# Tail of the edge-MLP row copy shared between two engines, and a reordered last chunk in the attention pass

A Trainium2 kernel in raw Bass, reviewed for correctness before it was run.

## The reference

~~~python
import numpy as np
import jax
import jax.numpy as jnp
def _softmax(x, axis=-1):
    return jax.nn.softmax(x, axis=axis)
def _gelu(x):
    return jax.nn.gelu(x, approximate=True)
def _silu(x):
    return jax.nn.silu(x)
def _sigmoid(x):
    return jax.nn.sigmoid(x)
def _layernorm(x, axis=-1, eps=1e-05):
    m = jnp.mean(x, axis=axis, keepdims=True)
    v = jnp.var(x, axis=axis, keepdims=True)
    return (x - m) / jnp.sqrt(v + eps)
def _scatter_add(tgt, idx, src, axis=0):
    return tgt.at[idx].add(src)
def _segment_sum(src, seg, n):
    return jax.ops.segment_sum(src, seg, n)
kernel_name = 'mk_gnn_preln_d2_gnn_r8_333e82'
def setup_inputs(seed: int=0):
    np.random.seed(seed)
    _w = jnp.asarray
    def _rec_inputs():
        import jax
        import jax.numpy as jnp
        _gk = jax.random.key(seed)
        x = -0.000202 + 1 * jax.random.normal(jax.random.fold_in(_gk, 1), (12500, 64), jnp.float32)
        _s = jax.random.randint(jax.random.fold_in(_gk, 2), (200000,), 0, 12500, jnp.int32)
        _d = jax.random.randint(jax.random.fold_in(_gk, 3), (200000,), 0, 12500, jnp.int32)
        _loop = jnp.arange(12500, dtype=jnp.int32)
        src = jnp.concatenate([_s, _d, _loop])
        dst = jnp.concatenate([_d, _s, _loop])
        _o = jnp.argsort(dst, stable=True)
        src = src[_o]
        dst = dst[_o]
        edge_attr_64 = -8.47137e-05 + 0.99988 * jax.random.normal(jax.random.fold_in(_gk, 12), (412500, 64), jnp.float32)
        return (x, src, dst, edge_attr_64)
    x, src, dst, edge_attr_64 = _rec_inputs()
    def _L0_gnn_setup():
        import jax, jax.numpy as jnp
        import numpy as np
        D = 64
        N_ATOMS = 12500
        N_BONDS = 187500
        def _gated_mlp(x, W1, b1, W2, b2, G1, g1, G2, g2):
            h = jax.nn.silu(x @ W1 + b1)
            h = jax.nn.silu(h @ W2 + b2)
            g = jax.nn.silu(x @ G1 + g1)
            g = jax.nn.sigmoid(g @ G2 + g2)
            return h * g
        key = jax.random.key(seed)
        ks = jax.random.split(key, 8)
        s = 1.0 / np.sqrt(D)
        return {'atom_features': jax.random.normal(ks[0], (N_ATOMS, D), jnp.float32), 'bond_features': jax.random.normal(ks[1], (N_BONDS, D), jnp.float32), 'W1': jax.random.normal(ks[2], (D, D), jnp.float32) * s, 'b1': jnp.zeros((D,), jnp.float32), 'W2': jax.random.normal(ks[3], (D, D), jnp.float32) * s, 'b2': jnp.zeros((D,), jnp.float32), 'G1': jax.random.normal(ks[4], (D, D), jnp.float32) * s, 'g1': jnp.zeros((D,), jnp.float32), 'G2': jax.random.normal(ks[5], (D, D), jnp.float32) * s, 'g2': jnp.zeros((D,), jnp.float32), 'bond_atom_indices': jax.random.randint(ks[6], (N_BONDS, 2), 0, N_ATOMS, jnp.int32)}
    _L0_gnn_all = _L0_gnn_setup()
    _L0_gnn_in = {k: v for k, v in _L0_gnn_all.items() if k in ('W1', 'b1', 'W2', 'b2', 'G1', 'g1', 'G2', 'g2')}
    del _L0_gnn_all
    def _L1_gnn_setup():
        import jax, jax.numpy as jnp
        import numpy as np
        N_NODES = 12500
        N_EDGES = 200000
        EMBED_DIM = 64
        NUM_HEADS = 4
        HEAD_DIM = EMBED_DIM // NUM_HEADS
        def mish(x):
            return x * jnp.tanh(jax.nn.softplus(x))
        key = jax.random.key(seed)
        ks = jax.random.split(key, 8)
        x = jax.random.normal(ks[0], (N_NODES, EMBED_DIM), dtype=jnp.float32)
        senders = jax.random.randint(ks[1], (N_EDGES,), 0, N_NODES, dtype=jnp.int32)
        receivers = jax.random.randint(ks[2], (N_EDGES,), 0, N_NODES, dtype=jnp.int32)
        sc = 1.0 / np.sqrt(EMBED_DIM)
        Ws = jax.random.normal(ks[3], (EMBED_DIM, NUM_HEADS, HEAD_DIM), dtype=jnp.float32) * sc
        bs = jnp.zeros((NUM_HEADS, HEAD_DIM), dtype=jnp.float32)
        Wr = jax.random.normal(ks[4], (EMBED_DIM, NUM_HEADS, HEAD_DIM), dtype=jnp.float32) * sc
        br = jnp.zeros((NUM_HEADS, HEAD_DIM), dtype=jnp.float32)
        aw = jax.random.normal(ks[5], (HEAD_DIM,), dtype=jnp.float32) * (1.0 / np.sqrt(HEAD_DIM))
        ab = jnp.zeros((1,), dtype=jnp.float32)
        return {'x': x, 'Ws': Ws, 'bs': bs, 'Wr': Wr, 'br': br, 'aw': aw, 'ab': ab, 'senders': senders, 'receivers': receivers}
    _L1_gnn_all = _L1_gnn_setup()
    _L1_gnn_in = {k: v for k, v in _L1_gnn_all.items() if k in ('Ws', 'bs', 'Wr', 'br', 'aw', 'ab')}
    del _L1_gnn_all
    return {'x': x, 'src': src, 'dst': dst, 'edge_attr_64': edge_attr_64, 'L0_gnn_W1': _L0_gnn_in['W1'], 'L0_gnn_b1': _L0_gnn_in['b1'], 'L0_gnn_W2': _L0_gnn_in['W2'], 'L0_gnn_b2': _L0_gnn_in['b2'], 'L0_gnn_G1': _L0_gnn_in['G1'], 'L0_gnn_g1': _L0_gnn_in['g1'], 'L0_gnn_G2': _L0_gnn_in['G2'], 'L0_gnn_g2': _L0_gnn_in['g2'], 'L1_gnn_Ws': _L1_gnn_in['Ws'], 'L1_gnn_bs': _L1_gnn_in['bs'], 'L1_gnn_Wr': _L1_gnn_in['Wr'], 'L1_gnn_br': _L1_gnn_in['br'], 'L1_gnn_aw': _L1_gnn_in['aw'], 'L1_gnn_ab': _L1_gnn_in['ab']}
def reference(x, src, dst, edge_attr_64, L0_gnn_W1, L0_gnn_b1, L0_gnn_W2, L0_gnn_b2, L0_gnn_G1, L0_gnn_g1, L0_gnn_G2, L0_gnn_g2, L1_gnn_Ws, L1_gnn_bs, L1_gnn_Wr, L1_gnn_br, L1_gnn_aw, L1_gnn_ab):
    import jax
    import jax.numpy as jnp
    def _L0_gnn_ref(atom_features, bond_features, W1, b1, W2, b2, G1, g1, G2, g2, bond_atom_indices):
        import jax, jax.numpy as jnp
        import numpy as np
        D = 64
        N_ATOMS = 12500
        N_BONDS = 187500
        def _gated_mlp(x, W1, b1, W2, b2, G1, g1, G2, g2):
            h = jax.nn.silu(x @ W1 + b1)
            h = jax.nn.silu(h @ W2 + b2)
            g = jax.nn.silu(x @ G1 + g1)
            g = jax.nn.sigmoid(g @ G2 + g2)
            return h * g
        messages = _gated_mlp(bond_features, W1, b1, W2, b2, G1, g1, G2, g2)
        recv = bond_atom_indices[:, 1]
        summed = jax.ops.segment_sum(messages, recv, num_segments=atom_features.shape[0])
        return atom_features + summed
    def _L1_gnn_ref(x, Ws, bs, Wr, br, aw, ab, senders, receivers):
        import jax, jax.numpy as jnp
        import numpy as np
        N_NODES = 12500
        N_EDGES = 200000
        EMBED_DIM = 64
        NUM_HEADS = 4
        HEAD_DIM = EMBED_DIM // NUM_HEADS
        def mish(x):
            return x * jnp.tanh(jax.nn.softplus(x))
        n = x.shape[0]
        s_proj = jnp.einsum('nf,fhd->nhd', x, Ws) + bs
        r_proj = jnp.einsum('nf,fhd->nhd', x, Wr) + br
        se = s_proj[senders]
        re = r_proj[receivers]
        logits = jnp.einsum('ehd,d->eh', mish(se + re), aw) + ab[0]
        lmax = jax.ops.segment_max(logits, receivers, num_segments=n)
        ex = jnp.exp(logits - lmax[receivers])
        denom = jax.ops.segment_sum(ex, receivers, num_segments=n)
        alpha = ex / denom[receivers]
        out = jax.ops.segment_sum(alpha[..., None] * se, receivers, num_segments=n)
        return out.reshape(n, -1)
    edge_index_t = jnp.stack([src, dst], axis=1)
    h = jnp.maximum(_layernorm(x, axis=-1), 0.0)
    x = x + _L0_gnn_ref(h, edge_attr_64, L0_gnn_W1, L0_gnn_b1, L0_gnn_W2, L0_gnn_b2, L0_gnn_G1, L0_gnn_g1, L0_gnn_G2, L0_gnn_g2, edge_index_t)
    h = jnp.maximum(_layernorm(x, axis=-1), 0.0)
    x = x + _L1_gnn_ref(h, L1_gnn_Ws, L1_gnn_bs, L1_gnn_Wr, L1_gnn_br, L1_gnn_aw, L1_gnn_ab, src, dst)
    return x
_drawn_inputs = setup_inputs
def setup_inputs(seed=0):
    import zlib
    import numpy as np
    out = dict(_drawn_inputs(seed))
    spreads = {'L0_gnn_b1': (0.0, 0.1),
     'L0_gnn_b2': (0.0, 0.1),
     'L0_gnn_g1': (0.0, 0.33),
     'L0_gnn_g2': (0.0, 0.1),
     'L1_gnn_bs': (0.0, 0.314),
     'L1_gnn_br': (0.0, 2.0)}
    factors = {'L1_gnn_Wr': 8.0, 'L1_gnn_aw': 5.338}
    for name, (base, spread) in spreads.items():
        noise = np.random.default_rng([zlib.crc32(name.encode()), seed]).standard_normal(out[name].shape)
        drawn = base * np.exp(spread * noise) if base else spread * noise
        out[name] = jnp.asarray(drawn.astype(out[name].dtype))
    for name, factor in factors.items():
        out[name] = (out[name] * factor).astype(out[name].dtype)
    return out
~~~

## The kernel before

This version passed the check below.

Parts that the change does not touch are left out, as marked.

~~~python
import concourse.bass as bass
from concourse import mybir
from contextlib import ExitStack
f32 = mybir.dt.float32
bf16 = mybir.dt.bfloat16
i32 = mybir.dt.int32
ALU = mybir.AluOpType
ACT = mybir.ActivationFunctionType
AX = mybir.AxisListType.X
P = 128
N = 12500
F = 64
E = 412500
H = 4
HD = F // H
T = 30
CH = -(-E // (T * P))
RUN = CH * T
LAST = (E - (P - 1) * RUN) // T
G = 5
TG = T // G
PAIRS = TG // 2
GC = PAIRS * P
NG = CH * G
QF = T * F
NP, NJ = 125, 100
JB = 10
NS = NJ // JB
SB, SL = 750, 550
NC = CH - 2
ROW = F + 2 * H
BIG = 1e30
EPS = 1e-5
def wait(eng, sem, value):
    if isinstance(value, int) and value <= 0:
        return
    eng.wait_ge(sem, value)
# ... lines 38 to 44 left out
def last_run_split(view, run_rows):
    body = view[0:(P - 1) * RUN]
    tail = view[(P - 1) * RUN:E]
    if run_rows:
        return (body.rearrange("(p c k) f -> p c (k f)", p=P - 1, c=CH),
                tail.rearrange("(c k) f -> c (k f)", k=T))
    return body.rearrange("(p c k) -> p c k", p=P - 1, c=CH), tail.rearrange("(c k) -> c k", k=T)
def load_chunk(sp, buf, split, chunk, tail_chunk, sem):
    body, tail = split
# ... lines 54 to 56 left out
def edge_mlp(nc, R, A, D):
    with ExitStack() as ctx:
        def sb(name, shape, dt=f32):
            return ctx.enter_context(nc.sbuf_tensor(name, shape, dt))
        def sem(name):
            return ctx.enter_context(nc.semaphore(name))
# ... lines 63 to 76 left out
        keepf = [sb(f"keepf{b}", [P, F, T]) for b in range(2)]
        sums = [sb(f"sums{b}", [P, F, T]) for b in range(2)]
        rows = [sb(f"rows{b}", [P, T, F]) for b in range(2)]
        junk1 = sb("junk1", [P, SB], bf16)
        junk2 = sb("junk2", [P, SL], bf16)
# ... lines 82 to 87 left out
        tr_ps = [ctx.enter_context(nc.psum_tensor(f"tr_ps{b}", [P, 512], f32)) for b in range(2)]
        h_ps = ctx.enter_context(nc.psum_tensor("h_ps", [P, 2, 512], f32))
        o_ps = [ctx.enter_context(nc.psum_tensor(f"o_ps{b}", [P, 2, 512], f32)) for b in range(2)]
# ... lines 91 to 104 left out
        edges_t_ready = sem("edges_t_ready")
        h_ready = sem("h_ready")
        hidden_ready = sem("hidden_ready")
        o_ready = sem("o_ready")
        biased = sem("biased")
        gated = sem("gated")
        msg_ready = sem("msg_ready")
        carried = sem("carried")
        scanned = sem("scanned")
        turn = sem("turn")
        keepf_ready = sem("keepf_ready")
        keepf_zeroed = sem("keepf_zeroed")
        state_ready = sem("state_ready")
        rows_ready = sem("rows_ready")
        stored = [sem(f"stored{b}") for b in range(2)]
        chain = sem("chain")
        counted1 = sem("counted1")
        counted2 = sem("counted2")
        block_known = sem("block_known")
        block_in = [sem(f"block_in{b}") for b in range(2)]
        block = ctx.enter_context(nc.Block())
        split = last_run_split(A["edge_attr_64"], True)
        sums_d = D["sums"][0:P * RUN, :].rearrange("(p c k) f -> p c (k f)", p=P, c=CH)
        HALF = CH // 2
        AHEAD = 3
        PIECES = 4
        WEIGHTS = 10
        def row(ap):
            return ap.rearrange("(a n) -> a n", a=1)
        dst = A["dst"]
        @block.sync
        def _(sp):
            def load(i, b, tail):
                load_chunk(sp, edges[b], split, i * 2 + b, tail, loaded[b])
            def store(c, b):
                sp.wait_ge(rows_ready, c + 1)
                sp.dma_start(sums_d[:, bass.ds(c, 1), :], rows[b][:, :, :].rearrange("p k f -> p (k f)").unsqueeze(1)).then_inc(stored[b], 16)
            def body(i, padded=False, first=False, last=False):
                for b in range(2):
                    if not last:
                        sp.wait_ge(transposed, (i * 2 + b + 1) * G)
                        load(i + 1, b, LAST - 1 if padded else (i + 1) * 2 + b)
                    if not (first and b == 0):
                        store(i * 2 + b - 1, 1 - b)
            one = dict(allow_slow_non_contiguous=True)
            load(0, 0, 0)
            sp.dma_start(sample[:, :], dst.rearrange("(p a k) -> p a k", p=NP, k=SL)[:, :, 0], **one).then_inc(sample_in, 16)
            sp.wait_ge(padded, 2)
            dst_body, dst_tail = dst[0:(P - 1) * RUN].rearrange("(p k) -> p k", k=RUN), dst[(P - 1) * RUN:E]
            sp.dma_start(dsti[0:112, :], dst_body[0:112, :]).then_inc(dst_in, 16)
            sp.dma_start(dsti[112:P - 1, :], dst_body[112:P - 1, :]).then_inc(dst_in, 16)
            sp.dma_start(dsti[P - 1:P, 0:LAST * T], dst_tail.rearrange("(a k) -> a k", a=1)).then_inc(dst_in, 16)
            sp.dma_start(near[1:P, 0:1], dst_body[:, RUN - 1:RUN], **one).then_inc(dst_in, 16)
            sp.dma_start(near[0:P - 2, 1:2], dst_body[1:, 0:1], **one).then_inc(dst_in, 16)
            sp.dma_start(near[P - 2:P - 1, 1:2], dst_tail[0:1].rearrange("(a k) -> a k", a=1)).then_inc(dst_in, 16)
            load(0, 1, 1)
            sp.wait_ge(sample_in, 16)
            sp.dma_start(D["samples"].rearrange("(p a) -> p a", p=NP), sample[:, :]).then_inc(sample_out, 16)
            sp.wait_ge(sample_out, 16)
            sp.dma_start(samples[:, :], row(D["samples"]).to_broadcast([P, SB])).then_inc(samples_in, 16)
            body(0, first=True)
            with sp.Fori(1, LAST // 2 - 1) as i:
                body(i)
            with sp.Fori(LAST // 2 - 1, HALF - 1) as i:
                body(i, padded=True)
            body(HALF - 1, last=True)
            store(CH - 1, 1)
            for b in range(2):
                sp.wait_ge(stored[b], 16 * HALF)
        @block.tensor
        def _(pe):
            def transpose(i, s):
                i, s = i + s // (2 * G), s % (2 * G)
                b, g = s // G, s % G
                if g == 0:
                    pe.wait_ge(loaded[b], i * 48 + 48)
                for j in range(PAIRS):
                    at = (g * TG + 2 * j) * F
                    last = nc.tensor.transpose(tr_ps[s % 2][:, j * P:(j + 1) * P], edges[b][:, at:at + 2 * F], R["ident"][:, :])
                last.then_inc(transposed, 1)
            def layer1(i, s):
                n = i * 2 * G + s
                pe.wait_ge(edges_t_ready, n + 1)
                wait(pe, hidden_ready, n)
                for a in range(2):
                    half = slice(F * a, F * a + F)
                    last = nc.tensor.matmul(h_ps[:, a, 0:GC], R["w1g1"][half, :], edges_t[s % 2][half, :], start=True, stop=True)
                last.then_inc(h_ready, 1)
            def layer2(i, s):
                n = i * 2 * G + s
                pe.wait_ge(hidden_ready, n + 1)
                wait(pe, gated, 2 * (n - 1))
                out, hid = o_ps[s % 2], hidden[s % 2]
# ... lines 198 to 204 left out
            def body(i, last=False):
                for s in range(2 * G):
                    if not (last and s + 1 >= 2 * G):
                        layer1(i + (s + 1) // (2 * G), (s + 1) % (2 * G))
                    if not (last and s + AHEAD >= 2 * G):
                        transpose(i, s + AHEAD)
                    layer2(i, s)
# ... lines 212 to 217 left out
            body(0)
            with pe.Fori(1, HALF - 1) as i:
                body(i)
            body(HALF - 1, last=True)
        @block.scalar
        def _(act):
# ... lines 224 to 235 left out
            def body(i, first=False, last=False):
                for s in range(2 * G):
                    if not (last and s + 1 >= 2 * G):
                        hid(i + (s + 1) // (2 * G), (s + 1) % (2 * G))
                    if not (first and s == 0):
                        outs(i + (s - 1) // (2 * G), (s - 1) % (2 * G))
            for k in range(2):
                rows_k = slice(F * k, F * k + F)
                act.dma_start(R["w1g1"][rows_k, 0:F], A["L0_gnn_W1"]).then_inc(weights_in, 16)
                act.dma_start(R["w1g1"][rows_k, F:2 * F], A["L0_gnn_G1"]).then_inc(weights_in, 16)
            act.dma_start(R["b1g1"][0:F, :], A["L0_gnn_b1"].rearrange("(p a) -> p a", a=1), allow_slow_non_contiguous=True).then_inc(weights_in, 16)
            act.dma_start(R["b1g1"][F:2 * F, :], A["L0_gnn_g1"].rearrange("(p a) -> p a", a=1), allow_slow_non_contiguous=True).then_inc(weights_in, 16)
            act.wait_ge(diag_zeroed, 1)
            act.dma_start(R["w2g2"][0:F, 0:F], A["L0_gnn_W2"]).then_inc(weights_in, 16)
            act.dma_start(R["w2g2"][F:2 * F, F:2 * F], A["L0_gnn_G2"]).then_inc(weights_in, 16)
            act.dma_start(R["b2g2"][:, 0:F], row(A["L0_gnn_b2"]).to_broadcast([P, F])).then_inc(weights_in, 16)
            act.dma_start(R["b2g2"][:, F:2 * F], row(A["L0_gnn_g2"]).to_broadcast([P, F])).then_inc(weights_in, 16)
            act.dma_start(R["wsr"][:, 0:F], A["L1_gnn_Ws"].rearrange("f h d -> f (h d)")).then_inc(later_in, 16)
            act.dma_start(R["wsr"][:, F:2 * F], A["L1_gnn_Wr"].rearrange("f h d -> f (h d)")).then_inc(later_in, 16)
            act.dma_start(R["bsr"][:, 0:F], row(A["L1_gnn_bs"].rearrange("h d -> (h d)")).to_broadcast([P, F])).then_inc(later_in, 16)
            act.dma_start(R["bsr"][:, F:2 * F], row(A["L1_gnn_br"].rearrange("h d -> (h d)")).to_broadcast([P, F])).then_inc(later_in, 16)
            for h in range(H):
                act.dma_start(R["aw"][:, h * HD:(h + 1) * HD], row(A["L1_gnn_aw"]).to_broadcast([P, HD])).then_inc(later_in, 16)
            act.dma_start(R["ab"][:, :], row(A["L1_gnn_ab"]).to_broadcast([P, 1])).then_inc(later_in, 16)
            act.wait_ge(weights_in, 16 * WEIGHTS)
            hid(0, 0)
            body(0, first=True)
            with act.Fori(1, HALF - 1) as i:
                body(i)
            body(HALF - 1, last=True)
            outs(HALF - 1, 2 * G - 1)
            act.wait_ge(later_in, 16 * 9)
        @block.vector
        def _(dve):
            def copy_t(i, s):
                n = i * 2 * G + s
                dve.wait_ge(transposed, n + 1)
                nc.vector.tensor_copy(edges_t[s % 2][:, :], tr_ps[s % 2][:, 0:GC]).then_inc(edges_t_ready, 1)
            def add_bias(i, s):
                dve.wait_ge(o_ready, i * 2 * G + s + 1)
                o = o_ps[s % 2][:, :, 0:GC].rearrange("p k (m c) -> p k m c", c=P)
                bias = R["b2g2"][:, :].unsqueeze(1).unsqueeze(1).to_broadcast([P, 2, PAIRS, P])
                nc.vector.tensor_tensor(o, o, bias, ALU.add).then_inc(biased, 1)
            def product(i, s):
                n = i * 2 * G + s
                b, g = s // G, s % G
                dve.wait_ge(gated, 2 * (n + 1))
                if g == 0:
                    wait(dve, scanned, (i * 2 + b - 1) * PIECES)
                out = msg[b][:, :, g * TG:(g + 1) * TG].rearrange("p f t -> p t f")
                nc.vector.scalar_tensor_tensor(out, gate[s % 2][:, :, :], 1.0, value[s % 2][:, :, :], ALU.add, ALU.mult)\
                    .then_inc(msg_ready, 1)
            def carry(c, b):
                dve.wait_ge(msg_ready, (c + 1) * G)
                wait(dve, scanned, c * PIECES)
                nc.vector.scalar_tensor_tensor(msg[b][:, :, 0], sums[1 - b][:, :, T - 1], R["keep"][:, bass.ds(c * T, 1)],
                                               msg[b][:, :, 0], ALU.mult, ALU.add).then_inc(carried, 1)
            def scan(c, b, k):
                if k == 0:
                    dve.wait_ge(keepf_zeroed, 2)
                    dve.wait_ge(carried, c + 1)
                    dve.wait_ge(keepf_ready, c + 1)
                    wait(dve, rows_ready, c - 1)
                fs = slice(k * F // PIECES, (k + 1) * F // PIECES)
                flat = [x[:, fs, :].rearrange("p f t -> p (f t)") for x in (sums[b], keepf[b], msg[b])]
                nc.vector.tensor_tensor_scan(flat[0], flat[1], flat[2], 0.0, ALU.mult, ALU.add).then_inc(scanned, 1)
            def find_block(i, b):
                q = i * 2 + b
# ... lines 304 to 314 left out
            def body(i, first=False, last=False):
                for s in range(2 * G):
                    if s % G == 2:
                        if not first:
                            find_edge(i - 1, s // G)
                        if not last:
                            find_block(i, s // G)
                    if not (last and s + AHEAD >= 2 * G):
                        copy_t(i + (s + AHEAD) // (2 * G), (s + AHEAD) % (2 * G))
                    add_bias(i, s)
                    if not (first and s == 0):
                        product(i + (s - 1) // (2 * G), (s - 1) % (2 * G))
                    b, g = s // G, s % G
                    if g > 0 and not (first and b == 0):
                        c = i * 2 + b - 1
                        if g == 1:
# ... lines 331 to 335 left out
            do = Order(dve, init)
            do(nc.vector.memset(sums[1][:, :, T - 1], 0.0))
            do(nc.vector.memset(R["keep"][:, 0:1], 0.0))
            dve.wait_ge(iotas, 2)
# ... lines 340 to 353 left out
            body(0, first=True)
            with dve.Fori(1, HALF - 1) as i:
                body(i)
            body(HALF - 1, last=True)
            product(HALF - 1, 2 * G - 1)
            carry(CH - 1, 1)
            for k in range(PIECES):
                scan(CH - 1, 1, k)
            dve.wait_ge(scanned, CH * PIECES)
            nc.vector.tensor_copy(R["state"][:, 0:F], sums[1][:, :, T - 1]).then_inc(state_ready, 1)
            dve.wait_ge(counted2, NC)
            do = Order(dve, chain)
# ... lines 366 to 380 left out
            do(nc.vector.tensor_tensor(R["mend"][:, :], fx[:, 0:1], fx[:, 2:3], ALU.add))
        @block.gpsimd
        def _(pool):
            def spread_keep(c, b):
                src = R["keep"][:, bass.ds(c * T + 1, T - 1)].unsqueeze(1).to_broadcast([P, F, T - 1])
                pool.sem_inc(turn, 1)
                nc.gpsimd.tensor_copy(keepf[b][:, :, 1:T], src).then_inc(keepf_ready, 1)
            def to_rows(i, b, first=False):
                c = i * 2 + b
                if not first:
                    pool.wait_ge(stored[b], i * 16)
                pool.wait_ge(scanned, (c + 1) * PIECES)
                pool.sem_inc(turn, 1)
                nc.gpsimd.tensor_copy(rows[b][:, :, :], sums[b][:, :, :].rearrange("p f t -> p t f")).then_inc(rows_ready, 1)
            def fetch_block(q, b):
                pool.wait_ge(block_known, q + 1)
                pool.sem_inc(turn, 1)
                pool.indirect_dma_start(out=block_of[b][:, :], out_offset=None, in_=A["dst"].rearrange("(a k) -> a k", k=SL),
                                        in_offset=bass.IndirectOffsetOnAxis(ap=block_id[b][:, :], axis=0)).then_inc(block_in[b], 16)
            nc.gpsimd.memset(R["ident"][:, :], 0.0).then_inc(ident_steps, 1)
            nc.gpsimd.iota(nidi[:, :], pattern=[[1, NC]], base=-1, channel_multiplier=NJ).then_inc(iotas, 1)
            nc.gpsimd.iota(pidi[:, :], pattern=[[1, 1]], base=0, channel_multiplier=1).then_inc(iotas, 1)
            pool.wait_ge(ident_steps, 1)
            nc.gpsimd.affine_select(out=R["ident"][:, :], in_=R["ident"][:, :], compare_op=ALU.not_equal, fill=1.0,
                                    base=0, pattern=[[-1, P]], channel_multiplier=1).then_inc(ident_steps, 1)
            for b in range(2):
                nc.gpsimd.memset(keepf[b][:, :, 0:1], 0.0).then_inc(keepf_zeroed, 1)
            pool.wait_ge(keep_ready, 1)
            spread_keep(0, 0)
            spread_keep(1, 1)
            for b in range(2):
                fetch_block(b, b)
                to_rows(0, b, first=True)
                spread_keep(2 + b, b)
            with pool.Fori(1, HALF - 1) as i:
                for b in range(2):
                    fetch_block(i * 2 + b, b)
                    to_rows(i, b)
                    spread_keep(i * 2 + b + 2, b)
            for b in range(2):
                to_rows(HALF - 1, b)
def update_nodes(nc, R, A, D):
    with ExitStack() as ctx:
        def sb(name, shape, dt=f32):
            return ctx.enter_context(nc.sbuf_tensor(name, shape, dt))
        def ps(name, shape):
            return ctx.enter_context(nc.psum_tensor(name, shape, f32))
        def sem(name):
            return ctx.enter_context(nc.semaphore(name))
        onw = sb("onw", [P, F])
        whl = sb("whl", [P, F])
        whl_t = sb("whl_t", [F, P])
        cin_t = sb("cin_t", [F, P + 1])
        got = sb("got", [P, F])
        half = sb("half", [NP, NJ])
        ends = [sb(f"ends{b}", [NP, JB], i32) for b in range(2)]
        starts = [sb(f"starts{b}", [NP, JB], i32) for b in range(2)]
        x = [sb(f"x_tile{b}", [NP, JB, F]) for b in range(2)]
        agg = [sb(f"agg{b}", [NP, JB, F]) for b in range(2)]
        xc = sb("xc", [NP, JB, F])
        sq = sb("sq", [NP, JB, F])
        st = sb("st", [NP, JB])
        std = sb("std", [NP, JB])
        epst = sb("epst", [NP, 1])
        hh = sb("hh", [NP, JB, F])
        hT = sb("hT", [F, JB, NP])
        sr = [sb(f"sr{b}", [NP, JB, 2 * F]) for b in range(2)]
# ... lines 448 to 478 left out
        block = ctx.enter_context(nc.Block())
        sums_d = D["sums"]
        x_v = A["x"].rearrange("(p j) f -> p j f", p=NP)
        s_tab = D["s_proj"].rearrange("(p j) f -> p j f", p=NP)
        r_tab = D["r_proj"].rearrange("(p j) f -> p j f", p=NP)
        HALF = NS // 2
        @block.sync
        def _(sp):
# ... lines 487 to 503 left out
            for b in range(2):
                sp.wait_ge(base_ready, b + 1)
                load_x(2 + b, b)
            with sp.Fori(0, HALF - 2) as i:
                tables(i)
            tables(HALF - 2, more=False)
            tables(HALF - 1, more=False)
            sp.wait_ge(src_in, 48)
            for b in range(2):
                sp.wait_ge(tabled[b], 32 * HALF)
        @block.gpsimd
        def _(pool):
            at = lambda ap: bass.IndirectOffsetOnAxis(ap=ap, axis=0)
# ... lines 517 to 531 left out
            for k in range(3):
                gather(k, k % 2)
            with pool.Fori(0, HALF - 2) as i:
                for b in range(2):
                    scatter(i * 2 + b, b)
# ... lines 537 to 541 left out
            for b in range(2):
                pool.wait_ge(scattered[b], 16 * JB * HALF)
        @block.tensor
        def _(pe):
# ... lines 546 to 565 left out
        def _(act):
# ... lines 567 to 569 left out
            def step(k, more=True):
# ... lines 571 to 574 left out
                for q, w in enumerate((4, 4, 2)):
                    nc.scalar.activation(hT[:, 4 * q:4 * q + w, :], hT_ps[:, q, 0:w * NP].rearrange("f (j n) -> f j n", n=NP), ACT.Copy)\
                        .then_inc(hT_part, 1)
                act.wait_ge(hT_part, k * 3 + 3)
# ... lines 579 to 587 left out
        def _(dve):
# ... lines 589 to 618 left out
            def step(i, b, count, first=False, last=False):
# ... lines 620 to 625 left out
                do(nc.vector.tensor_tensor(base, base, agg[b][:, :, :], ALU.add))
                if not last:
                    stage(k + 2, b)
                normalize(do, base, var_h, std_h, k)
                nc.vector.tensor_scalar(hh[:, :, :], xc[:, :, :], 0.0, None, ALU.max).then_inc(h_ready, 1)
                if not last:
                    dve.wait_ge(h_ready, k + 1)
                    first_part(do, i + 1, b)
                if not first:
                    dve.wait_ge(scattered[b], i * 16 * JB)
                    dve.wait_ge(tabled[b], i * 32)
# ... lines 637 to 643 left out
            STEP = 19
# ... lines 645 to 650 left out
            for b in range(2):
                step(0, b, done + b * STEP, first=True)
            with dve.Fori(1, HALF - 1) as i:
                for b in range(2):
                    step(i, b, i * (2 * STEP) + (done + b * STEP))
            for b in range(2):
                step(HALF - 1, b, done + (NS - 2) * STEP + 12 * b, last=True)
def attention(nc, R, A, D):
    with ExitStack() as ctx:
        def sb(name, shape, dt=f32):
            return ctx.enter_context(nc.sbuf_tensor(name, shape, dt))
        def sem(name):
            return ctx.enter_context(nc.semaphore(name))
        U = 4
# ... lines 665 to 684 left out
        heads = sb("heads", [P, F])
        rows = [sb(f"arows{b}", [P, T, ROW]) for b in range(2)]
        heads_in = sem("heads_in")
        heads_out = sem("heads_out")
# ... lines 689 to 708 left out
        summed = sem("summed")
        rows_ready = sem("rows_ready")
        stored = [sem(f"astored{b}") for b in range(2)]
        block = ctx.enter_context(nc.Block())
        NI = CH // U
        rs_d = D["sums"][0:P * RUN, :].rearrange("(p c k) f -> p c (k f)", p=P, c=CH)
        st_d = D["states"][0:P * RUN, :].rearrange("(p c k) f -> p c (k f)", p=P, c=CH)
        @block.sync
        def _(sp):
            def load(c, b):
                sp.dma_start(rs[b][:, :, :].rearrange("p k f -> p (k f)").unsqueeze(1), rs_d[:, bass.ds(c, 1), :]).then_inc(rs_in[b], 16)
            def store(c, b):
                sp.wait_ge(rows_ready, (c + 1) * 3)
                sp.dma_start(st_d[:, bass.ds(c, 1), :], rows[b][:, :, :].rearrange("p k f -> p (k f)").unsqueeze(1)).then_inc(stored[b], 16)
            def body(i, first=False, last=False):
                for u in range(U):
                    c = i * U + u
                    if not (last and u + 2 >= U):
                        sp.wait_ge(rnew_ready, c + 1)
                        load(c + 2, u % 2)
                    if not (first and u == 0):
                        store(c - 1, 1 - u % 2)
            sp.wait_ge(heads_in, 16)
            sp.dma_start(D["sums"][0:P * RUN, :].rearrange("(p k) f -> p k f", p=P)[:, 0:1, :], heads[:, :].unsqueeze(1)).then_inc(heads_out, 16)
            load(1, 1)
            sp.wait_ge(heads_out, 16)
# ... lines 735 to 738 left out
            body(NI - 1, last=True)
            store(CH - 1, 1)
            for b in range(2):
                sp.wait_ge(stored[b], 16 * CH // 2)
        @block.gpsimd
        def _(pool):
            def gather(i, u, first=False):
                c = i * U + u
                if not first:
                    pool.wait_ge(se_used, c - U + 1)
                    pool.wait_ge(idx_ready, c - U + 1)
# ... lines 750 to 764 left out
        def _(act):
            def spread(c, b):
                src = R["keep"][:, bass.ds(c * T + 1, T - 1)].unsqueeze(1).to_broadcast([P, F, T - 1])
                nc.scalar.activation(keepf[b][:, :, 1:T], src, ACT.Copy).then_inc(keepf_ready, 1)
            def index(c, u):
                nc.scalar.activation(idx[u][:, :], R["src"][:, bass.ds(c * T, T)], ACT.Copy).then_inc(idx_ready, 1)
            def body(i, first=False, last=False):
                for u in range(U):
# ... lines 773 to 779 left out
                    nc.scalar.activation(t2[:, :, :], t1[:, :, :], ACT.Tanh).then_inc(tanh_ready, 1)
                    if not (last and u + 2 >= U):
                        wait(act, held, c + 1)
                        spread(c + 2, b)
                    if not last:
                        act.wait_ge(gathered[u], i * 16 * T + 16 * T)
                        index(c + U, u)
# ... lines 787 to 789 left out
                    nc.scalar.activation(decf[:, :, 1:T].rearrange("p (h d) t -> p h d t", h=H),
                                         dec[:, :, 1:T].unsqueeze(2).to_broadcast([P, H, HD, T - 1]), ACT.Copy).then_inc(decf_ready, 1)
                    act.wait_ge(summed, (c + 1) * 2)
                    if not (first and u < 2):
                        act.wait_ge(stored[b], (i * (U // 2) + u // 2) * 16)
                    nc.scalar.activation(rows[b][:, :, 0:F], num[:, :, :].rearrange("p f t -> p t f"), ACT.Copy).then_inc(rows_ready, 1)
                    nc.scalar.activation(rows[b][:, :, F:F + H], den[:, :, 1:T + 1].rearrange("p h t -> p t h"), ACT.Copy).then_inc(rows_ready, 1)
                    nc.scalar.activation(rows[b][:, :, F + H:ROW], mx[:, :, 1:T + 1].rearrange("p h t -> p t h"), ACT.Copy).then_inc(rows_ready, 1)
            act.wait_ge(inited, 7)
            for b in range(2):
# ... lines 800 to 805 left out
        def _(dve):
            flat = lambda x: x.rearrange("p f t -> p (f t)")
            STEP = 19
            def edge_inputs(i, u):
                i, u = i + u // U, u % U
                c, b = i * U + u, u % 2
                kp = R["keep"][:, bass.ds(c * T, T)].unsqueeze(1).to_broadcast([P, F, T])
                dve.wait_ge(rs_in[b], (i * (U // 2) + u // 2) * 16 + 16)
                nc.vector.scalar_tensor_tensor(rnew[:, :, :], kp, 1.0, rs[b][:, :, :].rearrange("p k f -> p f k"),
                                               ALU.subtract, ALU.mult).then_inc(rnew_ready, 1)
                dve.wait_ge(rnew_ready, c + 1)
                wait(dve, held, c)
                nc.vector.scalar_tensor_tensor(rnew[:, :, 0], rneg[:, :, T - 1], R["keep"][:, bass.ds(c * T, 1)], rnew[:, :, 0],
                                               ALU.mult, ALU.add).then_inc(carried, 1)
                dve.wait_ge(carried, c + 1)
                dve.wait_ge(keepf_ready, c + 1)
                nc.vector.tensor_tensor_scan(flat(rneg[:, :, :]), flat(keepf[b][:, :, :]), flat(rnew[:, :, :]), 0.0, ALU.mult, ALU.add)\
                    .then_inc(held, 1)
                dve.wait_ge(held, c + 1)
                dve.wait_ge(gathered[u], i * 16 * T + 16 * T)
                nc.vector.tensor_tensor(z[b][:, :, :], se[u][:, :, :].rearrange("p k f -> p f k"), rneg[:, :, :], ALU.subtract)\
                    .then_inc(z_ready, 1)
            def body(i, last=False):
                for u in range(U):
                    c, b = i * U + u, u % 2
                    do = Order(dve, chain, c * STEP)
                    dve.wait_ge(expz_ready, c + 1)
                    nc.vector.tensor_scalar(t1[:, :, :], t1[:, :, :], 2.0 ** 60, None, ALU.min).then_inc(bounded, 1)
                    if not (last and u + 1 >= U):
                        edge_inputs(i, u + 1)
                    kp = R["keep"][:, bass.ds(c * T, T)]
                    do(nc.vector.tensor_scalar(kneg[:, :], kp, -1.0, BIG, ALU.add, ALU.mult))
                    dve.wait_ge(tanh_ready, c + 1)
                    do(nc.vector.tensor_tensor(t2[:, :, :], z[b][:, :, :], t2[:, :, :], ALU.mult))
                    do(nc.vector.tensor_tensor(t2[:, :, :], t2[:, :, :], R["aw"][:, :].unsqueeze(2).to_broadcast([P, F, T]), ALU.mult))
                    do(nc.vector.tensor_reduce(lg[:, :, :], t2[:, :, :].rearrange("p (h d) t -> p h t d", h=H), AX, ALU.add))
                    do(nc.vector.tensor_scalar(lg[:, :, :], lg[:, :, :], R["ab"][:, :], None, ALU.add))
                    wait(dve, rows_ready, c * 3)
                    for h in range(H):
                        do(nc.vector.tensor_tensor_scan(mx[:, h, 1:T + 1], kneg[:, :], lg[:, h, :], mx[:, h, 0:1], ALU.add, ALU.max))
                    do(nc.vector.tensor_tensor(exin[:, 0, :, :], mx[:, :, 0:T], mx[:, :, 1:T + 1], ALU.subtract))
                    do(nc.vector.tensor_scalar(exin[:, 0, :, :], exin[:, 0, :, :], 0.0, None, ALU.min))
                    nc.vector.tensor_tensor(exin[:, 1, :, :], lg[:, :, :], mx[:, :, 1:T + 1], ALU.subtract).then_inc(exin_ready, 1)
                    do(nc.vector.tensor_copy(mx[:, :, 0], mx[:, :, T]))
                    dve.wait_ge(ex_ready, c + 1)
                    nc.vector.tensor_tensor(dec[:, :, :], ex[:, 0, :, :], kp.unsqueeze(1).to_broadcast([P, H, T]), ALU.mult).then_inc(dec_ready, 1)
                    nc.vector.tensor_tensor(wse[:, :, :].rearrange("p (h d) t -> p h d t", h=H),
                                            se[u][:, :, :].rearrange("p k (h d) -> p h d k", h=H),
                                            ex[:, 1, :, :].unsqueeze(2).to_broadcast([P, H, HD, T]), ALU.mult).then_inc(se_used, 1)
                    dve.wait_ge(dec_ready, c + 1)
                    for h in range(H):
                        do(nc.vector.tensor_tensor_scan(den[:, h, 1:T + 1], dec[:, h, :], ex[:, 1, h, :], den[:, h, 0:1], ALU.mult, ALU.add))
                    do(nc.vector.tensor_copy(den[:, :, 0], den[:, :, T]))
                    do(nc.vector.tensor_tensor(tmp[:, :].rearrange("p (h d) -> p h d", h=H), num[:, :, T - 1].rearrange("p (h d) -> p h d", h=H),
                                               dec[:, :, 0:1].to_broadcast([P, H, HD]), ALU.mult))
                    dve.wait_ge(se_used, c + 1)
                    do(nc.vector.tensor_tensor(wse[:, :, 0], wse[:, :, 0], tmp[:, :], ALU.add))
                    dve.wait_ge(decf_ready, c + 1)
                    nc.vector.tensor_tensor_scan(flat(num[:, :, :]), flat(decf[:, :, :]), flat(wse[:, :, :]), 0.0, ALU.mult, ALU.add)\
                        .then_inc(summed, 1)
                    dve.wait_ge(summed, c * 2 + 1)
                    dve.sem_inc(summed, 1)
                    assert do.n == STEP, do.n
            for tile, value in ((keepf[0], 0.0), (keepf[1], 0.0), (decf, 0.0), (rneg, 0.0), (num, 0.0), (mx, -BIG), (den, 0.0)):
                nc.vector.memset(tile[:, :, :], value).then_inc(inited, 1)
            dve.wait_ge(inited, 7)
            edge_inputs(0, 0)
            body(0)
            with dve.Fori(1, NI - 1) as i:
                body(i)
            body(NI - 1, last=True)
            nc.vector.tensor_copy(R["state"][:, 0:F], num[:, :, T - 1]).then_inc(inited, 1)
            nc.vector.tensor_copy(R["state"][:, F:F + H], den[:, :, T]).then_inc(inited, 1)
            nc.vector.tensor_copy(R["state"][:, F + H:ROW], mx[:, :, T]).then_inc(inited, 1)
def finish(nc, R, A, D, out, ABW=F + H):
    with ExitStack() as ctx:
        def sb(name, shape, dt=f32):
            return ctx.enter_context(nc.sbuf_tensor(name, shape, dt))
        def ps(name, shape):
            return ctx.enter_context(nc.psum_tensor(name, shape, f32))
        def sem(name):
            return ctx.enter_context(nc.semaphore(name))
        drop = sb("drop", [P, H])
        drop_t = sb("drop_t", [H, P])
        mx_t = sb("mx_t", [H, P + 1])
        mio = sb("mio", [P, 2, H])
        e = sb("e", [P, 2, H])
        add = sb("add", [P, ABW])
        mul = sb("mul", [P, ABW])
        mul_t = sb("mul_t", [ABW, P])
# ... lines 896 to 920 left out
        def _(sp):
# ... lines 922 to 925 left out
            for b in range(2):
                sp.wait_ge(out_done[b], 16 * NS // 2)
        @block.gpsimd
        def _(pool):
            at = lambda ap: bass.IndirectOffsetOnAxis(ap=ap, axis=0)
# ... lines 931 to 961 left out
        def _(dve):
# ... lines 963 to 1004 left out
            def step(i, b, first=False, more=True):
# ... lines 1006 to 1010 left out
                do(nc.vector.tensor_tensor(inv[:, :, :], inv[:, :, :], R["pres"][:, cols].unsqueeze(2).to_broadcast([NP, JB, H]), ALU.mult))
                if not first:
                    dve.wait_ge(out_done[b], i * 16)
                do(nc.vector.tensor_tensor(res[b][:, :, :].rearrange("n j (h d) -> n j h d", h=H),
# ... lines 1015 to 1029 left out
def gnn_program(nc, A, out):
    D = {
        "samples": nc.dram_tensor("samples", [SB], i32).ap(),
        "sums": nc.dram_tensor("sums", [P * RUN, F], f32).ap(),
        "states": nc.dram_tensor("states", [P * RUN, ROW], f32).ap(),
        "s_proj": nc.dram_tensor("s_proj", [N, F], f32).ap(),
        "r_proj": nc.dram_tensor("r_proj", [N, F], f32).ap(),
    }
    with ExitStack() as ctx:
# ... lines 1039 to 1047 left out
        R = {k: ctx.enter_context(nc.sbuf_tensor(f"r_{k}", s, d)) for k, (s, d) in shapes.items()}
# ... lines 1049 to 1052 left out
_INS = ["x", "src", "dst", "edge_attr_64", "L0_gnn_W1", "L0_gnn_b1", "L0_gnn_W2", "L0_gnn_b2", "L0_gnn_G1", "L0_gnn_g1",
        "L0_gnn_G2", "L0_gnn_g2", "L1_gnn_Ws", "L1_gnn_bs", "L1_gnn_Wr", "L1_gnn_br", "L1_gnn_aw", "L1_gnn_ab"]
def kernel(**inputs):
# ... lines 1056 to 1060 left out
    for name in _INS:
        a = np.ascontiguousarray(inputs[name])
        arrays[f"in_{name}"] = a
        args[name] = nc.dram_tensor(f"in_{name}", a.shape, mybir.dt.from_np(a.dtype), kind="ExternalInput").ap()
    out = nc.dram_tensor("out_0", (N, F), f32, kind="ExternalOutput").ap()
# ... lines 1066 to 1068 left out
~~~

## The change

The change shortens the serial tails of two pipelined passes. In the edge MLP, the last chunk's feature-major to row-major copy is split: GpSimd copies edge slots 0 to 7 and ScalarE, idle by then, copies slots 8 to 29, and the final store waits for both parts. In the attention pass, the last chunk's input preparation on VectorE moves behind the second-to-last chunk's work, so that chunk's results leave earlier.

~~~diff
--- before.py
+++ after.py
@@ -127,8 +127,9 @@
         sums_d = D["sums"][0:P * RUN, :].rearrange("(p c k) f -> p c (k f)", p=P, c=CH)
         HALF = CH // 2
         AHEAD = 3
         PIECES = 4
+        SHARE = 8
         WEIGHTS = 10
         def row(ap):
             return ap.rearrange("(a n) -> a n", a=1)
         dst = A["dst"]
@@ -167,8 +168,9 @@
                 body(i)
             with sp.Fori(LAST // 2 - 1, HALF - 1) as i:
                 body(i, padded=True)
             body(HALF - 1, last=True)
+            sp.wait_ge(rows_ready, CH + 1)
             store(CH - 1, 1)
             for b in range(2):
                 sp.wait_ge(stored[b], 16 * HALF)
         @block.tensor
@@ -264,8 +266,11 @@
                 body(i)
             body(HALF - 1, last=True)
             outs(HALF - 1, 2 * G - 1)
             act.wait_ge(later_in, 16 * 9)
+            act.wait_ge(stored[1], (HALF - 1) * 16)
+            act.wait_ge(scanned, CH * PIECES)
+            nc.scalar.activation(rows[1][:, SHARE:T, :], sums[1][:, :, SHARE:T].rearrange("p f t -> p t f"), ACT.Copy).then_inc(rows_ready, 1)
         @block.vector
         def _(dve):
             def copy_t(i, s):
                 n = i * 2 * G + s
@@ -416,10 +421,12 @@
                 for b in range(2):
                     fetch_block(i * 2 + b, b)
                     to_rows(i, b)
                     spread_keep(i * 2 + b + 2, b)
-            for b in range(2):
-                to_rows(HALF - 1, b)
+            to_rows(HALF - 1, 0)
+            pool.wait_ge(stored[1], (HALF - 1) * 16)
+            pool.wait_ge(scanned, CH * PIECES)
+            nc.gpsimd.tensor_copy(rows[1][:, 0:SHARE, :], sums[1][:, :, 0:SHARE].rearrange("p f t -> p t f")).then_inc(rows_ready, 1)
 def update_nodes(nc, R, A, D):
     with ExitStack() as ctx:
         def sb(name, shape, dt=f32):
             return ctx.enter_context(nc.sbuf_tensor(name, shape, dt))
@@ -830,9 +837,9 @@
                     c, b = i * U + u, u % 2
                     do = Order(dve, chain, c * STEP)
                     dve.wait_ge(expz_ready, c + 1)
                     nc.vector.tensor_scalar(t1[:, :, :], t1[:, :, :], 2.0 ** 60, None, ALU.min).then_inc(bounded, 1)
-                    if not (last and u + 1 >= U):
+                    if not (last and u + 2 >= U):
                         edge_inputs(i, u + 1)
                     kp = R["keep"][:, bass.ds(c * T, T)]
                     do(nc.vector.tensor_scalar(kneg[:, :], kp, -1.0, BIG, ALU.add, ALU.mult))
                     dve.wait_ge(tanh_ready, c + 1)
@@ -865,8 +872,10 @@
                         .then_inc(summed, 1)
                     dve.wait_ge(summed, c * 2 + 1)
                     dve.sem_inc(summed, 1)
                     assert do.n == STEP, do.n
+                    if last and u + 2 == U:
+                        edge_inputs(i, u + 1)
             for tile, value in ((keepf[0], 0.0), (keepf[1], 0.0), (decf, 0.0), (rneg, 0.0), (num, 0.0), (mx, -BIG), (den, 0.0)):
                 nc.vector.memset(tile[:, :, :], value).then_inc(inited, 1)
             dve.wait_ge(inited, 7)
             edge_inputs(0, 0)
~~~

## The check

The check is the build for the chip, then a run in the instruction-level simulator with its race detector on. The run must end, and the outputs must be finite and agree with the reference within bounds. The ways it can end:

A. it passes
B. a data race: two accesses to the same memory (SBUF, PSUM or DRAM) that nothing orders, a PSUM bank conflict among them
C. a semaphore race: a wait that different increments can meet, or an increment or clear that is not ordered with a wait and can change what the wait sees
D. deadlock or hang: instructions wait on each other for ever, whether the build finds the cycle, the simulator stops, or the run times out
E. NaN or inf turns up in an output or on the way
F. wrong values: finite, but they differ from the reference by more than the check allows
G. a read of memory that was never written or still holds another tile's data, or an access out of bounds
H. the build refuses the kernel: no space, an operand or instruction that the hardware rules do not allow, or a check of the builder such as low-precision accumulation
I. the chip stops the program with an error

## The review, before the run

Constants: `CH` = ceil(412500 / 3840) = 108, `HALF` = 54, `PIECES` = 4, `U` = 4, `NI` = 27.

**Split copy, data side.**
- The two writes to `rows[1]` are disjoint: `0:SHARE` on GpSimd and `SHARE:T` on ScalarE, with matching slices of `sums[1]`.
- Reuse of `rows[1]` is guarded on both engines by `stored[1]` >= 53*16 = 848. That is exactly the stores of chunks 1, 3, ..., 105.
- `sums[1]` is complete at `scanned` >= 432, and both engines wait for it. VectorE afterwards only reads it, for `R["state"]`.
- All operands are fp32 in SBUF, and a ScalarE Copy with a permuted source already occurs in attention.
- GpSimd drops one `sem_inc(turn, 1)`. No wait on `turn` is visible.

**Split copy, `rows_ready`.** Before the change only GpSimd incremented it, so the value c+1 meant that chunks 0 to c were in place. Now GpSimd adds 107 for chunks 0 to 106 and one more for its share of chunk 107, and ScalarE adds one. The total is 109.
- The new `sp.wait_ge(rows_ready, CH + 1)` asks for all 109, so the last store is sound. The wait for 108 inside `store(CH - 1, 1)` is then already met.
- `scan(107)` waits for 106. ScalarE's increment follows that scan through `scanned`, so it cannot stand in there.
- The doubtful wait is the one before it. In `body(HALF - 1, last=True)` with b = 1, SP runs `store(106, 0)`, which waits for `rows_ready` >= 107. That should mean GpSimd's 107th copy, into `rows[0]`.

Does anything order ScalarE's increment after that copy?
- `stored[1]` >= 848 proves only that chunk 105 was stored, so `rows_ready` was at least 106.
- `scanned` >= 432 comes from VectorE. For chunk 107 VectorE needs `rows_ready` >= c-1 = 106, and `keepf_ready` >= 108.
- GpSimd issues `spread_keep(107)` before `to_rows(HALF - 1, 0)`, so `keepf_ready` says nothing about chunk 106.

Nothing closes it. With GpSimd still copying chunk 106 and the count at 106, ScalarE may finish its share of chunk 107 and raise the count to 107. SP then stores `rows[0]` while GpSimd writes it. The Trainium skill's "Trainium Architecture — The Big Picture" says that engines run their own streams and meet only through semaphores, so likely timing is no protection.

Timing does favour the intended order. GpSimd may start chunk 106 at `scanned` = 428. VectorE still has a product, a carry and four 480-element scan pieces to do, and ScalarE then copies 1408 elements per partition. Values would probably be right in the simulator. A race detector should still object that either of two unordered increments can meet the wait for 107.

A separate semaphore for ScalarE's part would remove this. So would a ScalarE wait for `rows_ready` >= 107 before its copy.

**Attention reorder.**
- In the last trip the early call is skipped for u = 2 and u = 3, and `edge_inputs(i, 3)` runs once after u = 2. Every chunk is still prepared exactly once.
- `edge_inputs` takes no `chain` step, so `do.n == STEP` still holds.
- Its inputs do not depend on the moved work. SP loads chunk 107 after `rnew_ready` >= 106. ScalarE spreads `keepf` for 107 after `held` >= 106. GpSimd's gather needs `se_used` >= 104.
- SP's remaining waits in that trip concern `rows_ready` up to chunk 106. ScalarE's visible work on chunk 106 needs nothing from 107. No cycle appears.
- `rnew`, `rneg` and `z[1]` are rewritten later than before, after their readers.

Numerics are unchanged, and no new memory is allocated or read before it is written.

Least trusted place: `sp.wait_ge(rows_ready, c + 1)` in `store` at c = 106, beside ScalarE's `.then_inc(rows_ready, 1)`.

Chances: A 19%, B 10%, C 63%, D 3%, E 1%, F 2%, G 1%, H 1%, I 0%.

Forecast: C

## The result

The version failed with a semaphore race.

~~~text
SemaphoreRace: Activation (I-1000) increments semaphore 128:rows_ready from 107 to 108 and is not ordered after SP (I-213)'s wait for it >= 107, which can be met by Pool (I-1563) (incremented it to 107) and also by this update: on hardware the wait may pass after either.
~~~

## The repair

A later version passed the same check. Against the failing version:

~~~diff
--- before.py
+++ after.py
@@ -109,18 +109,19 @@
         biased = sem("biased")
         gated = sem("gated")
         msg_ready = sem("msg_ready")
         carried = sem("carried")
         scanned = sem("scanned")
         turn = sem("turn")
         keepf_ready = sem("keepf_ready")
         keepf_zeroed = sem("keepf_zeroed")
         state_ready = sem("state_ready")
+        last_rows = sem("last_rows")
         rows_ready = sem("rows_ready")
         stored = [sem(f"stored{b}") for b in range(2)]
         chain = sem("chain")
         counted1 = sem("counted1")
         counted2 = sem("counted2")
         block_known = sem("block_known")
         block_in = [sem(f"block_in{b}") for b in range(2)]
         block = ctx.enter_context(nc.Block())
         split = last_run_split(A["edge_attr_64"], True)
@@ -131,20 +132,23 @@
         SHARE = 8
         WEIGHTS = 10
         def row(ap):
             return ap.rearrange("(a n) -> a n", a=1)
         dst = A["dst"]
         @block.sync
         def _(sp):
             def load(i, b, tail):
                 load_chunk(sp, edges[b], split, i * 2 + b, tail, loaded[b])
-            def store(c, b):
-                sp.wait_ge(rows_ready, c + 1)
+            def store(c, b, last=False):
+                if last:
+                    sp.wait_ge(last_rows, 2)
+                else:
+                    sp.wait_ge(rows_ready, c + 1)
                 sp.dma_start(sums_d[:, bass.ds(c, 1), :], rows[b][:, :, :].rearrange("p k f -> p (k f)").unsqueeze(1)).then_inc(stored[b], 16)
             def body(i, padded=False, first=False, last=False):
                 for b in range(2):
                     if not last:
                         sp.wait_ge(transposed, (i * 2 + b + 1) * G)
                         load(i + 1, b, LAST - 1 if padded else (i + 1) * 2 + b)
                     if not (first and b == 0):
                         store(i * 2 + b - 1, 1 - b)
             one = dict(allow_slow_non_contiguous=True)
@@ -163,20 +167,19 @@
             sp.dma_start(D["samples"].rearrange("(p a) -> p a", p=NP), sample[:, :]).then_inc(sample_out, 16)
             sp.wait_ge(sample_out, 16)
             sp.dma_start(samples[:, :], row(D["samples"]).to_broadcast([P, SB])).then_inc(samples_in, 16)
             body(0, first=True)
             with sp.Fori(1, LAST // 2 - 1) as i:
                 body(i)
             with sp.Fori(LAST // 2 - 1, HALF - 1) as i:
                 body(i, padded=True)
             body(HALF - 1, last=True)
-            sp.wait_ge(rows_ready, CH + 1)
-            store(CH - 1, 1)
+            store(CH - 1, 1, last=True)
             for b in range(2):
                 sp.wait_ge(stored[b], 16 * HALF)
         @block.tensor
         def _(pe):
             def transpose(i, s):
                 i, s = i + s // (2 * G), s % (2 * G)
                 b, g = s // G, s % G
                 if g == 0:
                     pe.wait_ge(loaded[b], i * 48 + 48)
@@ -263,19 +266,19 @@
             hid(0, 0)
             body(0, first=True)
             with act.Fori(1, HALF - 1) as i:
                 body(i)
             body(HALF - 1, last=True)
             outs(HALF - 1, 2 * G - 1)
             act.wait_ge(later_in, 16 * 9)
             act.wait_ge(stored[1], (HALF - 1) * 16)
             act.wait_ge(scanned, CH * PIECES)
-            nc.scalar.activation(rows[1][:, SHARE:T, :], sums[1][:, :, SHARE:T].rearrange("p f t -> p t f"), ACT.Copy).then_inc(rows_ready, 1)
+            nc.scalar.activation(rows[1][:, SHARE:T, :], sums[1][:, :, SHARE:T].rearrange("p f t -> p t f"), ACT.Copy).then_inc(last_rows, 1)
         @block.vector
         def _(dve):
             def copy_t(i, s):
                 n = i * 2 * G + s
                 dve.wait_ge(transposed, n + 1)
                 nc.vector.tensor_copy(edges_t[s % 2][:, :], tr_ps[s % 2][:, 0:GC]).then_inc(edges_t_ready, 1)
             def add_bias(i, s):
                 dve.wait_ge(o_ready, i * 2 * G + s + 1)
                 o = o_ps[s % 2][:, :, 0:GC].rearrange("p k (m c) -> p k m c", c=P)
@@ -419,19 +422,19 @@
                 spread_keep(2 + b, b)
             with pool.Fori(1, HALF - 1) as i:
                 for b in range(2):
                     fetch_block(i * 2 + b, b)
                     to_rows(i, b)
                     spread_keep(i * 2 + b + 2, b)
             to_rows(HALF - 1, 0)
             pool.wait_ge(stored[1], (HALF - 1) * 16)
             pool.wait_ge(scanned, CH * PIECES)
-            nc.gpsimd.tensor_copy(rows[1][:, 0:SHARE, :], sums[1][:, :, 0:SHARE].rearrange("p f t -> p t f")).then_inc(rows_ready, 1)
+            nc.gpsimd.tensor_copy(rows[1][:, 0:SHARE, :], sums[1][:, :, 0:SHARE].rearrange("p f t -> p t f")).then_inc(last_rows, 1)
 def update_nodes(nc, R, A, D):
     with ExitStack() as ctx:
         def sb(name, shape, dt=f32):
             return ctx.enter_context(nc.sbuf_tensor(name, shape, dt))
         def ps(name, shape):
             return ctx.enter_context(nc.psum_tensor(name, shape, f32))
         def sem(name):
             return ctx.enter_context(nc.semaphore(name))
         onw = sb("onw", [P, F])
~~~

## Which parts matter

Each of these was run through the same check:

- only the part of the repair at lines 118 to 118 (from `rows_ready = sem("rows_ready")`) of the failing version: failed with a semaphore race, as before
- the repair without its part at lines 172 to 173 (from `sp.wait_ge(rows_ready, CH + 1)`) of the failing version: deadlocked ("DeadlockException: Deadlock detected! / simulate(): machine quiescent with 5 timeline(s) still parked — deadlock: /   core 0 I-1573: parked on SemWait { wait: SyncWait { sync_type: semaphore, id: 97, ant_name: Some("barrier_Pool_Activation_PE_DVE_SP_release"), wait_mode: sem_ge_imm, wait_value: Some(1), wait_reg: None }, receive_overhead_ns: 4 }")
- the repair without its part at lines 272 to 272 (from `nc.scalar.activation(rows[1][:, SHARE:T, :], sums[1][:, :, SHARE:T].re`) of the failing version: failed with a semaphore race, as before
- the repair without its part at lines 428 to 428 (from `nc.gpsimd.tensor_copy(rows[1][:, 0:SHARE, :], sums[1][:, :, 0:SHARE].r`) of the failing version: deadlocked ("DeadlockException: Deadlock detected! / simulate(): machine quiescent with 5 timeline(s) still parked — deadlock: /   core 0 I-1572: parked on SemWait { wait: SyncWait { sync_type: semaphore, id: 97, ant_name: Some("barrier_Pool_Activation_PE_DVE_SP_release"), wait_mode: sem_ge_imm, wait_value: Some(1), wait_reg: None }, receive_overhead_ns: 4 }")

## Why

`CH` is 108. Before the change `rows_ready` had one incrementing engine, GpSimd, adding one per chunk, so the value c + 1 meant that chunks 0 to c had been copied into `rows`. SP relies on that in `store`: `sp.wait_ge(rows_ready, c + 1)`.

The change gives the last chunk's copy to two engines, and both end in `.then_inc(rows_ready, 1)`. GpSimd adds 107 for chunks 0 to 106 and one for its share of chunk 107. ScalarE adds one for its share. The total is 109, so the new `sp.wait_ge(rows_ready, CH + 1)` is a sound wait for everything.

The fault lies at an earlier wait. In SP's `body(HALF - 1, last=True)`, with b = 1, `store(i * 2 + b - 1, 1 - b)` is `store(106, 0)`. It waits for 107 and then reads `rows[0]`. The increment it means is GpSimd's 107th.

The waits ahead of ScalarE's increment that bear on these rows are `stored[1]` >= 848 and `scanned` >= 432. The first shows that chunk 105 was stored, so the count had reached 106. The second shows that VectorE finished chunk 107. Neither shows that GpSimd finished copying chunk 106, nor that SP has passed its wait.

The tool's message has the same numbers. In the run Pool took the count to 107 and Activation took it from 107 to 108. Had Activation come first, its increment would have made 107. The tool reports that possible order, not a wrong value seen.

The repair declares `last_rows`, moves both final increments to it, and makes the last store wait with `sp.wait_ge(last_rows, 2)`. `rows_ready` again has GpSimd as its only incrementer. `last_rows` has two increments and one wait for their full sum, so their order does not matter. This cures the fault: the store of chunk 106 can now be released only by GpSimd's copy of chunk 106.

The runs of parts agree:
- Declaring the semaphore alone leaves the race.
- Leaving ScalarE's increment on `rows_ready` leaves the race, so moving that one line is what removes it.
- Leaving GpSimd's last increment on `rows_ready` gives no race report but a deadlock. `last_rows` then stops at 1, and SP waits for 2 at the final store.
- Leaving SP's old lines also deadlocks. `sp.wait_ge(rows_ready, CH + 1)` comes after `body(HALF - 1, last=True)` and asks for 109. Only 107 increments go there, and the two final copies in ScalarE's and GpSimd's code raise `last_rows` instead.

In both deadlocks the printed timeline is parked on a barrier release. That fits engines that finished the block and wait for SP, but SP's own parked wait is not printed.

GpSimd's move and SP's new wait therefore keep the counts consistent with ScalarE's move; they do not themselves remove the race. The edit to `store` was not tested apart. By its text it supplies the `last` argument that the final call uses. The attention reorder has nothing to do with the fault: the repair leaves it as it was, and the repaired version passed.

The evidence does not settle how close the two increments come in time. A ScalarE wait for `rows_ready` >= 107 before its copy would also make GpSimd's 107th increment come first. It was not run, and whether the checker would accept it is not shown.

## On a chip

It could do harm on a chip: if ScalarE finishes first, SP can start the store of `rows[0]` while GpSimd is still writing chunk 106, and old or mixed rows can go to `D["sums"]` without an error. This rests on the code and on the Trainium skill's "Trainium Architecture — The Big Picture", by which engines run in parallel and are ordered only by semaphores; no hardware run is shown, and in the simulated run Pool's increment came first.

## The review in hindsight

The review named the failing pair before the run: SP's wait for 107 in `store(106, 0)` and ScalarE's `.then_inc(rows_ready, 1)`.

The deciding step was the question "Does anything order ScalarE's increment after that copy?", followed by reducing each of ScalarE's waits to what it proves: `stored[1]` >= 848 gives 106, and VectorE's chunk 107 also needs only 106. It did not stop at the final wait for 109, which is correct. It also expected Pool's increment to come first in the simulator, which the message confirms.

Its first remedy, a separate semaphore for ScalarE's part, matches the line that the runs show to be decisive. Its second, a ScalarE wait for 107, is stated as certain although nothing run shows that the checker accepts it.

## What to carry to other kernels

When a second engine begins to increment a counter that so far had one incrementer, recheck every earlier wait on it, not just the new final one: an intermediate value loses its meaning unless the new increment is ordered behind the old increments that make up that value. Give split work its own semaphore and wait for the full sum of its parts. Move every increment and the matching wait together, since the runs that left one of them behind raced again or deadlocked.
